# A change to a kernel

A Trainium2 kernel in raw Bass. Each change is traced through the code before it is run; then its result is given, and at the end why.

## The inputs

From the reference program:

~~~python
kernel_name = 'mk_decoder_postln_d1_seqx_r8_f3f241'
~~~

The reference program's inputs, by name, type and shape:

~~~text
x: float32 [4, 256, 256]
ctx_2048: float32 [4, 256, 256]
L0_attn_Wq: float32 [256, 256]
L0_attn_bq: float32 [256]
L0_attn_Wk: float32 [256, 64]
L0_attn_bk: float32 [64]
L0_attn_Wv: float32 [256, 64]
L0_attn_bv: float32 [64]
L0_attn_Wo: float32 [256, 256]
L0_attn_bo: float32 [256]
L0_xattn_w: float32 [256]
L0_xattn_u: float32 [256]
L0_ffn_gate_w: float32 [256, 8]
L0_ffn_up_w: float32 [256, 1024]
L0_ffn_down_w: float32 [1024, 256]
L0_ffn_expert_weight: float32 [256, 256]
L0_ffn_ln_gamma: float32 [256]
L0_ffn_ln_beta: float32 [256]
~~~

## The kernel

This version passes the check below. Parts that the changes do not touch are left out, as marked.

~~~python
import concourse.bass as bass
from concourse import mybir
from contextlib import ExitStack
import numpy as np
def decoder_layer(nc, x, x_cols, ctx_cols, w_qk, w_post, up_w, down_w, out):
    fp32, bf16 = mybir.dt.float32, mybir.dt.bfloat16
    ALU = mybir.AluOpType
    ACT = mybir.ActivationFunctionType
    AX = mybir.AxisListType.X
    B, T, D = out.shape
    P = 128
    TT = T // P
    CT = D // P
    HD = 8
    KVD = 64
    NG = KVD // HD
    REP = D // KVD
    GS = 4
    NSET = NG // GS
    HS = GS * REP
    PARTS = 3
    HT = 2
    HALF = P // HT
    HH = HS // HT
    JH = GS // HT
    BLOCKS = [(0, 0), (0, 1), (1, 0), (0, 2), (1, 1), (2, 0)]
    SCALE = float(np.float32(1.0) / np.sqrt(np.float32(HD)))
    NI = 8
    NE = 8
    EPS = 1e-5
    NEG = -1e38
    ONE_PAIR = 1.0 + 2.0 ** -9 - 2.0 ** -16
    UNITS = 16
    PERIOD = TT * UNITS
    GROUPS = TT * B
    CHUNKS = [(b, (h,)) for b in range(B) for h in range(TT)]
    NC = len(CHUNKS)
    WIDE = sum(b < B - 1 for b, tiles in CHUNKS)
    PAIRING = 15
    AT = {
# ... lines 41 to 184 left out
        "down0_3": (675, -1, 1064, -1, 1215, -1, 1299, -1),
        "h3": (687, 845, 1077, 1120, 1221, 1284, 1312, 1340),
        "expert1": (-1, 688, -1, 992, -1, 1252, -1, 1301),
        "st2": (689, 866, 1086, 1123, 1263, 1291, 1313, 1341),
        "tp1": (-1, 709, -1, 993, -1, 1253, -1, 1323),
        "eo1": (-1, 721, -1, 1018, -1, 1256, -1, 1324),
        "down1_0": (-1, 792, -1, 1078, -1, 1272, -1, 1322),
        "down1_1": (-1, 822, -1, 1092, -1, 1279, -1, 1328),
        "down1_2": (-1, 823, -1, 1109, -1, 1280, -1, 1329),
        "down1_3": (-1, 835, -1, 1110, -1, 1281, -1, 1336),
        "var2": (868, 899, 1087, 1124, 1264, 1309, 1314, 1342),
        "pow2": (896, 952, 1088, 1133, 1265, 1315, 1320, 1343),
        "nor2": (912, 973, 1093, 1197, 1277, 1316, -1, -1),
        "h4": (927, 1056, 1151, 1198, 1278, 1318, 1333, 1345),
        "st3": (977, 1057, 1188, 1237, 1302, 1330, 1334, 1346),
        "var3": (984, 1058, 1189, 1239, 1303, 1331, 1335, 1347),
        "pow3": (1039, 1059, 1190, 1240, 1304, 1332, 1338, 1348),
        "nor3": (1040, 1066, 1219, 1282, 1305, 1337, 1339, 1350),
        "store": (1049, 1258, 1273, 1283, 1327, 1344, 1349, 1351),
    }
    WARM = 8
    TICKS = range(max(max(v) for v in AT.values()) + 1)
    SQ_POOL = ()
    LOAD_AFTER = (0, 0, 0, 0, 0, 12, 24, 0, 0, 40, 0, 0, 0, 0)
    PARCELS = ((0,), (1,))
    NP = len(PARCELS)
    SCORE_MAX, SCORE_EXP, MAX_OF, EXP_OF = ({tick: n for n, tick in enumerate(AT[name])}
                                            for name in ("score_max", "score_exp", "max", "exp"))
    def before(p, batches=1):
        return max([q + 1 for q in range(p) if CHUNKS[q][0] <= CHUNKS[p][0] - batches
                    and set(CHUNKS[q][1]) & set(CHUNKS[p][1])], default=0)
    def chunk_of(b, tile):
        return next(p for p, (batch, tiles) in enumerate(CHUNKS) if batch == b and tile in tiles)
    def columns_of(p):
        tiles = CHUNKS[p][1]
        return slice(tiles[0] * P, (tiles[-1] + 1) * P)
    def width(p):
        return P * len(CHUNKS[p][1])
    def up_count(p):
        return NI * width(p) // (2 * T)
    DOWN_PARTS = 4
    ectx = ExitStack()
    with ectx:
        def sb(name, shape, dt=fp32):
            return ectx.enter_context(nc.sbuf_tensor(name, shape, dt))
        def ps(name, shape, dt=fp32):
            return ectx.enter_context(nc.psum_tensor(name, shape, dt))
        def sem(name):
            return ectx.enter_context(nc.semaphore(name))
        def flat(ap):
            return ap.rearrange("p a b -> p (a b)")
# ... lines 236 to 238 left out
        down_sb = sb("down_sb", [P, NI, D])
        def columns(packed, at, n):
            return packed[:, at:at + n]
        KV_COLS = CT * 2 * KVD + NSET + 1
        wkv_cols = columns(qk_sb, 0, CT * 2 * KVD).rearrange("p (c n) -> p c n", c=CT)
# ... lines 244 to 248 left out
        VECS = CT * (2 * D + NE)
# ... lines 250 to 254 left out
        ident = sb("ident", [P, P])
        ident_bf = sb("ident_bf", [P, P], bf16)
        minus_half = sb("minus_half", [P, TT])
        x_in = [sb(f"x_in{b}", [P, TT, D]) for b in range(B)]
# ... lines 259 to 263 left out
        k_rest, v_t = [kv[0:KVD] for kv in kv_rest], [kv[KVD:2 * KVD] for kv in kv_rest]
        q_rows = [sb(f"q_rows{b}", [P, NSET, HH, T], bf16) for b in range(B)]
        k_rows = [sb(f"k_rows{b}", [P, NSET * JH, T], bf16) for b in range(B)]
        sel_q = flat(up_sb[:, :, :]).bitcast(bf16)[:, 0:PARTS * P * HD].rearrange("p (a x i r) -> p a x i r", a=PARTS, x=HH, r=HD)
        sel_k = flat(down_sb[:, :, :]).bitcast(bf16)[0:KVD, 0:PARTS * KVD * HD] \
            .rearrange("p (a x i r) -> p a x i r", a=PARTS, x=NSET * JH, r=HD)
        one_row = sb("one_row", [P, 1])
        v_cols = [sb(f"v_cols{b}", [P, TT * NSET, GS * 32 + HS]) for b in range(B)]
# ... lines 272 to 275 left out
        max_t = sb("max_t", [P, NSET, P], bf16)
        probs = [sb(f"probs{i}", [P, REP * P]) for i in range(8)]
        heads_t = [sb(f"heads_t{i}", [P, REP * P]) for i in range(2)]
        inv_sum = sb("inv_sum", [P, NSET, REP * GS])
        att = sb("att", [P, TT, CT, P])
        att_t = sb("att_t", [P, CT, T])
# ... lines 282 to 291 left out
        q_rest = [q_rest_first[:, :, :], q_rest_first[:, :, :], wgt[:, 0], wgt[:, 1]]
        new_v = sb("new_v", [P, 2, CT, T])
        y_num = sb("y_num", [P, CT, T])
        y_den = sb("y_den", [P, CT, T])
        y_inv = sb("y_inv", [P, CT, T])
        y_t = sb("y_t", [P, CT, T])
        h2 = sb("h2", [P, TT, D])
        x2 = [sb(f"x2_{i}", [P, TT, D]) for i in range(2)]
        x2_beta = [sb(f"x2_beta{i}", [P, TT, D]) for i in range(2)]
        x2_t = sb("x2_t", [P, CT, T])
        top8 = sb("top8", [P, TT, 8])
        route = sb("route", [P, TT])
        expert_out = sb("expert_out", [P, TT, D])
        relu_t = [sb(f"relu_t{i}", [P, 2 * T]) for i in range(2)]
        inner_t = sb("inner_t", [P, NI, T])
        h3 = sb("h3", [P, TT, D])
        y_out = sb("y_out", [P, TT, D])
        stats = [sb(f"stats{i}", [P, TT, 6]) for i in range(4)]
        mean_var = [sb(f"mean_var{i}", [P, TT, 2]) for i in range(4)]
        var_eps = [sb(f"var_eps{i}", [P, TT]) for i in range(4)]
        rstd = [sb(f"rstd{i}", [P, TT]) for i in range(4)]
        neg_mean = [sb(f"neg_mean{i}", [P, TT]) for i in range(4)]
        offset = [sb(f"offset{i}", [P, TT]) for i in range(4)]
        ps_max = [ps(f"ps_max{i}", [P, 2, T]) for i in range(2)]
        ps_exp = [ps(f"ps_exp{i}", [P, REP * P]) for i in range(2)]
        ps_heads = [ps(f"ps_heads{i}", [P, REP * P]) for i in range(2)]
        ps_a = ps("ps_a", [P, 2 * T])
        ps_b = ps("ps_b", [P, 2 * T])
        ps_a_bf = ps_a[:, 0:T].bitcast(bf16)
        def by_class(name):
            return sem(f"{name}_early"), sem(f"{name}_last")
        s_wkv = sem("s_wkv")
        s_wq = sem("s_wq")
        s_w_post = sem("s_w_post")
        s_up = sem("s_up")
        s_down = sem("s_down")
        s_x = [sem(f"s_x_in{b}") for b in range(B)]
        s_xt = [sem(f"s_xt{b}") for b in range(B)]
        s_ctx = [sem(f"s_ctx_in{b}") for b in range(B)]
        s_warm = sem("s_warm")
        s_ident = sem("s_ident")
        s_ones = sem("s_ones")
        s_const = sem("s_const")
        s_zeros = sem("s_zeros")
        s_q0_zero = sem("s_q0_zero")
        s_a = sem("s_a")
        s_a_read = sem("s_a_read")
        s_ffn = [sem(f"s_ffn{i}") for i in range(6)]
        s_ffn_read = [sem(f"s_ffn_read{i}") for i in range(6)]
        s_q0 = sem("s_q0")
        s_k1, s_krest, s_k2, s_k3 = sem("s_k1"), sem("s_krest"), sem("s_k2"), sem("s_k3")
        s_q1, s_qrest, s_q2, s_q3 = ([sem(f"s_{n}_{g}") for g in range(NSET)] for n in ("q1", "qrest", "q2", "q3"))
        s_rows = [[sem(f"s_rows{b}_{g}") for g in range(NSET)] for b in range(B)]
        s_sel_zero, s_sel_q, s_sel_k, s_one_row = sem("s_sel_zero"), sem("s_sel_q"), sem("s_sel_k"), sem("s_one_row")
        s_ksel, s_krow0, s_qsel, s_qrow0 = sem("s_ksel"), sem("s_krow0"), sem("s_qsel"), sem("s_qrow0")
        s_krows = [sem(f"s_krows{b}") for b in range(B)]
        s_max_mm = sem("s_max_mm")
        s_max = sem("s_max")
        s_mparts = [sem(f"s_mparts{n}") for n in range(NP)]
        s_mrows = [[sem(f"s_mrows{i}_{g}") for g in range(NSET)] for i in range(3)]
        s_exp_mm = sem("s_exp_mm")
        s_exp = sem("s_exp")
        s_pv = sem("s_pv")
        s_heads, s_headst, s_att = sem("s_heads"), sem("s_headst"), sem("s_att")
        s_xbo = sem("s_xbo")
        s_var = [sem(f"s_var{k}") for k in range(4)]
        s_negmean = [sem(f"s_negmean{k}") for k in range(4)]
        s_rstd = [sem(f"s_rstd{k}") for k in range(4)]
        s_offset = [sem(f"s_offset{k}") for k in range(4)]
        s_x1 = by_class("s_x1")
        s_delta = [sem(f"s_delta{c}") for c in range(CT)]
        s_arg = [sem(f"s_arg{i}") for i in range(2)]
        s_wgt = [sem(f"s_wgt{i}") for i in range(2)]
        s_newv = [sem(f"s_newv{i}") for i in range(2)]
        s_den = sem("s_den")
        s_num = sem("s_num")
        s_yden = by_class("s_yden")
        s_ynum = sem("s_ynum")
        s_ylog = sem("s_ylog")
        s_yinv = sem("s_yinv")
        s_yunit = by_class("s_yunit")
        s_yraw = by_class("s_yraw")
        s_y = sem("s_y")
        s_x2 = by_class("s_x2")
        s_x2b = sem("s_x2b")
        s_route = [sem(f"s_route{i}") for i in range(TT)]
        s_relu = sem("s_relu")
        s_inner = sem("s_inner")
# ... lines 380 to 385 left out
        def heads_of(v):
            return v[:, :, 0:GS * 32].rearrange("p x (j d) -> p x j d", d=32)
        def in_order(steps):
            return sorted((step for step in steps if AT[step[0]][step[1]] >= 0), key=lambda step: AT[step[0]][step[1]])
        A_BY = in_order([(name, b) for name in ("k", "q0", "q1", "v") for b in range(B)
# ... lines 391 to 393 left out
        A_USE = {use: i for i, use in enumerate(A_BY)}
        def a_done(engine, use):
            engine.wait_ge(s_a_read, A_USE[use] + 1)
        def a_filled(engine, use):
            engine.wait_ge(s_a, A_USE[use] + 1)
        def maxima_of(i):
            tile = 1 - (i - PAIRING) % 4 // JH
            k = sum(1 - (m - PAIRING) % 4 // JH == tile for m in range(i))
            return k // 4, JH * tile + k // 2 % 2, k % 2
        def first_step(use):
            name, p = use
            return (f"up{2 * int(name[1])}" if name[0] == "u" else f"{name}_0" if name[0] == "d" else name), p
        ffn_banks = [ps_b[:, :], flat(ps_max[0][:, :, :]), flat(ps_max[1][:, :, :]), ps_exp[0][:, :], ps_exp[1][:, :],
                     ps_heads[0][:, :]]
        def ffn_bank(name, p):
            if p < WIDE:
                return 0
            if name.startswith("u"):
                return 3 + int(name[1:]) % 2
            return {"expert0": 1, "expert1": 2, "down0": 0, "down1": 5}[name]
        FFN_USES = [(name, p) for p in range(NC)
                    for name in [f"expert{i}" for i in CHUNKS[p][1]] + [f"u{u}" for u in range(up_count(p))]
                    + [f"down{i}" for i in CHUNKS[p][1]]]
        FFN_USE = {}
# ... lines 418 to 421 left out
        def ffn_filled(engine, name, p):
            engine.wait_ge(s_ffn[ffn_bank(name, p)], FFN_USE[name, p] + 1)
        def ffn_read(engine, name, p):
            engine.wait_ge(s_ffn_read[ffn_bank(name, p)], FFN_USE[name, p] + 1)
        def down_part(p, i):
            k = ffn_bank(f"down{i}", p)
            return ffn_banks[k][:, i * D:i * D + D] if p < WIDE else ffn_banks[k][:, 0:D]
        def ups_before(p):
            return sum(up_count(q) for q in range(p))
        def downs_read(engine, p):
            for i in CHUNKS[p][1]:
                ffn_read(engine, f"down{i}", p)
        def stores(p, i):
            return sum(CHUNKS[q][1][0] == i for q in range(p))
        def stored(engine, p):
            i = CHUNKS[p][1][0]
            engine.wait_ge(s_store[i], 16 * stores(p + 1, i))
        def chunk_done(engine, sems, p):
            engine.wait_ge(sems[p >= WIDE], p + 1 - WIDE * (p >= WIDE))
        def routes_before(p, i):
            return sum(i in CHUNKS[q][1] for q in range(p))
        def units_up_to(s, sets):
            return UNITS * s + max(i for i in range(UNITS) if maxima_of(i)[0] in sets) + 1
        def of_sets(tile, sets):
            return tile[:, sets[0]:sets[-1] + 1]
        def row_block(rows, r):
            return rows[r::HD]
        def q_row_copies(engine, b, g, qp, among=range(PARTS)):
            for r, block in enumerate(BLOCKS):
                if block[0] == qp and block[1] in among:
                    engine.dma_start(row_block(q_rows[b][:, g], r), q_parts[b % 2][:, qp, g, :]) \
                        .then_inc(s_rows[b][g], 16)
        def k_row_copies(engine, b, kp):
            for r, block in enumerate(BLOCKS):
                if block[1] == kp:
                    engine.dma_start(row_block(k_rows[b][:, :, :], r), k_parts[b % 2][:, kp, :]) \
                        .then_inc(s_krows[b], 16)
        def rows_of_part(side, part):
            return [r for r, block in enumerate(BLOCKS) if block[side] == part]
        def runs(rows):
            return [rows[0:2], rows[2:]] if len(rows) > 2 else [rows]
        def picked(ap, rows):
            return ap[:, :, :, rows[0]:rows[-1] + 1:max(rows[-1] - rows[0], 1)]
        def selector(engine_copy, sel, side, n, heads, done):
            for part in range(PARTS):
                for rows in runs(rows_of_part(side, part)):
                    if rows:
                        src = ident[0:n, 0:n].rearrange("p (i x r) -> p x i r", x=heads, r=1)
                        engine_copy(picked(sel[:, part], rows),
                                    src.broadcast_to([n, heads, n // heads, len(rows)])).then_inc(done, 1)
        SEL_COPIES = sum(len([r for r in runs(rows_of_part(0, part)) if r]) for part in range(PARTS))
        k_banks = [ps_b, ps_exp[1]]
        q_banks = [ps_exp[0], ps_heads[0], ps_b, ps_exp[1]]
        def q_bank(b, g):
            return ps_heads[g][:, 0:T] if b == 0 else ps_a[:, 0:T]
        block = ectx.enter_context(nc.Block())
        @block.sync
        def _(sp):
            def load(j):
                tiles = ((x_t[1], x_cols[1], s_xt[1]), (x_t[2], x_cols[2], s_xt[2]), (x_t[3], x_cols[3], s_xt[3]),
                         (x_in[0], x[0], s_x[0]), (ctx_t[0], ctx_cols[0], s_ctx[0]),
                         (post_sb, w_post, s_w_post), (up_sb, up_w, s_up), (x_in[1], x[1], s_x[1]), (ctx_t[1], ctx_cols[1], s_ctx[1]),
                         (down_sb, down_w, s_down), (x_in[2], x[2], s_x[2]), (ctx_t[2], ctx_cols[2], s_ctx[2]),
                         (x_in[3], x[3], s_x[3]), (ctx_t[3], ctx_cols[3], s_ctx[3]))
                dst, src, done = tiles[j]
                if j == 3:
                    sp.wait_ge(s_rows[0][1], 16 * len(BLOCKS))
                if LOAD_AFTER[j]:
                    sp.wait_ge(s_max, LOAD_AFTER[j])
                sp.dma_start(dst[:] if len(dst.shape) == 2 else flat(dst[:, :, :]), src).then_inc(done, 16)
            sp.dma_start(flat(x_t[0][:, :, :]), x_cols[0]).then_inc(s_xt[0], 16)
            sp.dma_start(qk_sb[:, KV_COLS:], w_qk[:, KV_COLS:]).then_inc(s_wq, 16)
            for tick in TICKS:
# ... lines 495 to 512 left out
                for s in range(GROUPS):
                    b, h = s // TT, s % TT
                    for n, sets in enumerate(PARCELS):
                        if AT[f"mc{n}"][s] == tick:
                            a_done(sp, (f"m{n}", s))
                            for g in sets:
                                sp.dma_start(row_block(q_rows[b][:, g, :, h * P:h * P + P], len(BLOCKS)),
                                             max_t[:, g, :]).then_inc(s_mrows[s % 3][g], 16)
                for p, (b, tiles) in enumerate(CHUNKS):
# ... lines 522 to 528 left out
            for i in range(TT):
                sp.wait_ge(s_store[i], 16 * stores(NC, i))
        @block.tensor
        def _(pe):
            def open_a(use):
                if A_USE[use] >= 1:
                    a_done(pe, A_BY[A_USE[use] - 1])
            def open_ffn(name, p):
                k, n = ffn_bank(name, p), FFN_USE[name, p]
                if n >= 1:
                    pe.wait_ge(s_ffn_read[k], n)
                elif k in (1, 2):
                    pe.wait_ge(s_max, UNITS * GROUPS)
                elif k in (3, 4):
                    pe.wait_ge(s_exp, UNITS * GROUPS)
                elif k == 5:
                    pe.wait_ge(s_att, GROUPS - 1)
            def transposes(src, p):
                n = width(p)
                for c in range(CT):
                    for k, i in enumerate(CHUNKS[p][1]):
                        last = nc.tensor.transpose(ps_a[:, c * n + k * P:c * n + k * P + P],
                                                   src[:, i, c * P:c * P + P], ident[:, :])
                last.then_inc(s_a, 1)
            def maxima_unit(s, i):
                n, b, h = UNITS * s + i, s // TT, s % TT
                g, j, half = maxima_of(i)
                at, jj = HALF * (j // JH), j % JH
                if b == 0:
                    if h == 0 and i % 8 == 0:
                        pe.wait_ge(s_krow0, g + 1)
                    if h == 0 and g == 0:
                        pe.wait_ge(s_qrow0, 2 * jj + half + 1)
                elif h == 0 and i == 0:
                    pe.wait_ge(s_krows[b], 16 * len(BLOCKS))
                if h == 0 and i % 8 == 0 and (b >= 1 or g >= 1):
                    pe.wait_ge(s_rows[b][g], 16 * len(BLOCKS))
                if n >= 2:
                    pe.wait_ge(s_max, n - 1)
                for r in range(2):
                    last = nc.tensor.matmul(ps_max[n % 2][:, r, :],
                                            q_rows[b][at:at + HALF, g, REP * jj + 2 * half + r, h * P:h * P + P],
                                            k_rows[b][at:at + HALF, JH * g + jj, :], start=True, stop=True)
                last.then_inc(s_max_mm, 1)
            def exp_unit(s, i):
                n, b, h = UNITS * s + i, s // TT, s % TT
                g, kt, j = i // 8, (i // 4) % 2, i % 4
                at, jj = HALF * (j // JH), j % JH
                if i % 8 == 0:
                    pe.wait_ge(s_mrows[s % 3][g], 16 * (s // 3 + 1))
                if n >= 2:
                    pe.wait_ge(s_exp, n - 1)
                nc.tensor.matmul(ps_exp[n % 2][:, :], k_rows[b][at:at + HALF, JH * g + jj, kt * P:kt * P + P],
                                 q_rows[b][at:at + HALF, g, REP * jj:REP * jj + REP, h * P:h * P + P],
                                 start=True, stop=True).then_inc(s_exp_mm, 1)
            def pv_group(s, i):
                n, b = 4 * s + i, s // TT
                g, kt = i // 2, i % 2
                if s % TT == 0 and i == 0:
                    a_done(pe, ("v", b))
                pe.wait_ge(s_exp, 4 * n + 4)
                if i == 0 and s < 2:
                    pe.wait_ge(s_qrest[s], 1)
                if i == 0 and s >= 2:
                    pe.wait_ge(s_att, s - 1)
                for j in range(GS):
                    at = (NSET * kt + g) * (GS * 32 + HS) + 32 * j - HS * g
                    last = nc.tensor.matmul(ps_heads[s % 2][32 * j:32 * j + 32, :], flat(v_cols[b][:, :, :])[:, at:at + 32],
                                            probs[(4 * n + j) % 8][:, :], start=(i == 0), stop=(i == 2 * NSET - 1))
                last.then_inc(s_pv, 1)
            def idle_matmul(src):
                nc.tensor.matmul(ps_exp[0][:, :], src[:, 0:P], src[:, 0:P].rearrange("p (a t) -> p a t", a=1)
                                 .broadcast_to([P, REP, P]), start=True, stop=True)
            pe.wait_ge(s_warm, 1)
            for i in range(WARM):
                idle_matmul(flat(max_t[:, :, :]))
            pe.wait_ge(s_ident, 2)
            for tick in TICKS:
                n = SCORE_EXP.get(tick)
                if n is not None:
                    exp_unit(n // UNITS, n % UNITS)
                n = SCORE_MAX.get(tick)
                if n is not None:
                    maxima_unit(n // UNITS, n % UNITS)
                for kp, done in enumerate((s_k1, s_k2, s_k3)):
                    if AT["ksel"][kp] == tick:
                        pe.wait_ge(done, 1)
                        if kp == 0:
                            pe.wait_ge(s_sel_k, SEL_COPIES)
                        for x in range(NSET * JH):
                            ins = nc.tensor.matmul(k_banks[x // 2][:, x % 2 * T:x % 2 * T + T],
                                                   sel_k[:, kp, x].rearrange("p i r -> p (i r)"), k_parts[0][:, kp, :],
                                                   start=(kp == 0 and x % 2 == 0),
                                                   stop=(kp == PARTS - 1 and x % 2 == 1))
                            if kp == PARTS - 1 and x % 2 == 1:
                                ins.then_inc(s_ksel, 1)
                for x, bank in enumerate(q_banks):
                    for qp, done in enumerate((s_q1, s_q2, s_q3)):
                        if AT[f"qsel{x}"][qp] == tick:
                            pe.wait_ge(done[0], 1)
                            if x == 0 and qp == 0:
                                pe.wait_ge(s_sel_q, SEL_COPIES)
                            if x == 1 and qp == 0:
                                pe.wait_ge(s_qrest[0], 1)
                            if x >= 2 and qp == 0:
                                pe.wait_ge(s_krow0, x - 1)
                            for y in range(2):
                                ins = nc.tensor.matmul(bank[:, y * T:y * T + T], sel_q[:, qp, 2 * x + y].rearrange("p i r -> p (i r)"),
                                                       q_parts[0][:, qp, 0, :],
                                                       start=(qp == 0 and y == 0), stop=(qp == PARTS - 1 and y == 1))
                            if qp == PARTS - 1:
                                ins.then_inc(s_qsel, 1)
                if tick in AT.get("idle", ()):
                    idle_matmul(ident_bf)
                for b in range(B):
                    if AT["k"][b] == tick:
                        if b == 0:
                            pe.wait_ge(s_wkv, 16)
                        open_a(("k", b))
                        pe.wait_ge(s_xt[b], 16)
                        for c in range(CT):
                            last = nc.tensor.matmul(ps_a[:, 0:T], wkv_cols[:, c, :], x_t[b][:, c, :],
                                                    start=(c == 0), stop=(c == CT - 1))
                        last.then_inc(s_a, 1)
                    for g in range(NSET):
                        if AT[f"q{g}"][b] == tick:
                            if b == 0:
                                pe.wait_ge(s_wq, 16)
                            else:
                                open_a((f"q{g}", b))
                            pe.wait_ge(s_xt[b], 16)
                            for c in range(CT):
                                last = nc.tensor.matmul(q_bank(b, g), wq_cols[:, c, g * P:g * P + P],
                                                        x_t[b][:, c, :], start=(c == 0), stop=(c == CT - 1))
                            last.then_inc(s_q0 if b == 0 else s_a, 1)
                    if AT["v"][b] == tick:
                        open_a(("v", b))
                        a_done(pe, ("k", b))
                        for i in range(TT):
                            last = nc.tensor.transpose(ps_a[:, i * KVD:i * KVD + KVD], v_t[b % 2][:, i * P:i * P + P],
                                                       ident[KVD:P, KVD:P])
                        last.then_inc(s_a, 1)
                for s in range(GROUPS):
                    for n, sets in enumerate(PARCELS):
                        if AT[f"m{n}"][s] == tick:
                            open_a((f"m{n}", s))
                            pe.wait_ge(s_mparts[n], s + 1)
                            for g in sets:
                                last = nc.tensor.transpose(ps_a_bf[:, g * P:g * P + P],
                                                           maxima_hi[s % 2][:, g].rearrange("p u a h -> p (u a h)"),
                                                           ident_bf[:, :])
                            last.then_inc(s_a, 1)
                    for i in range(2 * NSET):
                        if AT[f"pv{i}"][s] == tick:
                            pv_group(s, i)
                    if AT["ht"][s] == tick:
                        pe.wait_ge(s_heads, s + 1)
                        for r in range(REP):
                            last = nc.tensor.transpose(ps_heads[s % 2][:, r * P:r * P + P],
                                                       heads_t[s % 2][:, r * P:r * P + P], ident[:, :])
                        last.then_inc(s_headst, 1)
                for p, (b, tiles) in enumerate(CHUNKS):
                    n = width(p)
                    if AT["att"][p] == tick:
                        open_a(("att", p))
                        pe.wait_ge(s_att, TT * b + tiles[-1] + 1)
                        for c in range(CT):
                            for k, i in enumerate(tiles):
                                last = nc.tensor.transpose(ps_a[:, c * n + k * P:c * n + k * P + P], att[:, i, c, :],
                                                           ident[:, :])
                        last.then_inc(s_a, 1)
                    if AT["op"][p] == tick:
# ... lines 701 to 704 left out
                        for k, i in enumerate(tiles):
                            for c in range(CT):
                                last = nc.tensor.matmul(ps_a[:, k * D:k * D + D], att_t[:, c, i * P:i * P + P],
                                                        wo_sb[:, c, :], start=(c == 0), stop=(c == CT - 1))
                        last.then_inc(s_a, 1)
# ... lines 710 to 713 left out
                    if AT["yt"][p] == tick:
                        open_a(("yt", p))
                        pe.wait_ge(s_y, p + 1)
                        for k, i in enumerate(tiles):
                            for c in range(CT):
                                last = nc.tensor.transpose(ps_a[:, k * D + c * P:k * D + c * P + P],
                                                           y_t[:, c, i * P:i * P + P], ident[:, :])
                        last.then_inc(s_a, 1)
# ... lines 722 to 725 left out
                    for i in tiles:
                        if AT[f"expert{i}"][p] == tick:
# ... lines 728 to 730 left out
                            for c in range(CT):
                                last = nc.tensor.matmul(ffn_banks[k][:, 0:D + NE], x2_t[:, c, i * P:i * P + P],
                                                        expert_sb[:, c, :], start=(c == 0), stop=(c == CT - 1))
                            last.then_inc(s_ffn[k], 1)
# ... lines 735 to 770 left out
        def _(act):
            def evacuate(use, dst):
                a_filled(act, use)
                nc.scalar.activation(dst, ps_a[:, 0:CT * width(use[1])].rearrange("p (c t) -> p c t", c=CT),
                                     ACT.Copy).then_inc(s_a_read, 1)
            def affine(dst, src, k, i):
                return nc.scalar.activation(dst, src, ACT.Identity, scale=rstd[k][:, i:i + 1],
                                            bias=offset[k][:, i:i + 1])
            def normalise(k, p, src, dst, done):
                act.wait_ge(s_offset[k], p + 1)
                for i in CHUNKS[p][1]:
                    last = affine(dst[:, i, :], src[:, i, :], k, i)
                last.then_inc(done, 1)
# ... lines 784 to 788 left out
            for tick in TICKS:
# ... lines 790 to 796 left out
                for x in range(2):
                    if AT["kev"][x] == tick:
                        act.wait_ge(s_ksel, x + 1)
                        act.wait_ge(s_one_row, 1)
                        nc.scalar.activation(flat(k_rows[0][:, 2 * x:2 * x + 2, :]), k_banks[x][:, :],
                                             ACT.Identity, bias=one_row[:, 0:1]).then_inc(s_krow0, 1)
                for x in range(4):
                    if AT["qev"][x] == tick:
                        act.wait_ge(s_qsel, x + 1)
                        nc.scalar.activation(flat(q_rows[0][:, 0, 2 * x:2 * x + 2, :]), q_banks[x][:, :],
                                             ACT.Copy).then_inc(s_qrow0, 1)
                for b in range(B):
                    if AT["kv"][b] == tick:
# ... lines 810 to 944 left out
        def _(gp):
            npool = [0]
            def own(ins):
                ins.then_inc(s_pool, 1)
                npool[0] += 1
                gp.wait_ge(s_pool, npool[0])
# ... lines 951 to 953 left out
            gp.wait_ge(s_ident, 1)
            gp.tensor_copy(ident_bf[:], ident[:]).then_inc(s_ident, 1)
            for i in range(2):
                gp.memset(maxima[i][:, :, :, PARTS:HD], 0.0).then_inc(s_zeros, 1)
            own(gp.memset(v_cols[0][:], 0.0))
            gp.memset(heads_of(v_cols[0])[:, :, :, HD:HD + 1], 1.0).then_inc(s_const, 1)
            def bonus():
                gp.wait_ge(s_w_post, 16)
                gp.tensor_tensor(bonus_decay[:, 0, :], decay_sb[:, :], bonus_sb[:, :], ALU.add).then_inc(s_const, 1)
                gp.wait_ge(s_const, B + 5)
                gp.tensor_scalar(bonus_decay[:, 1, :], bonus_decay[:, 0, :], -1.0, None, ALU.mult).then_inc(s_const, 1)
                gp.wait_ge(s_const, B + 6)
            for tick in TICKS:
                for b in range(1, B):
                    if AT["clear_k"][b] == tick:
                        gp.memset(flat(k_rows[b][:, :, :]).bitcast(fp32), ONE_PAIR).then_inc(s_ones, 1)
                    if AT["clear_q"][b] == tick:
                        gp.memset(q_rows[b][:].rearrange("p g h t -> p (g h t)").bitcast(fp32), 0.0).then_inc(s_ones, 1)
                    if AT["clear_v"][b] == tick:
                        own(gp.memset(v_cols[b][:], 0.0))
# ... lines 974 to 1023 left out
                                if part < PARTS - 1:
                                    own(ins)
                            ins.then_inc(s_mparts[n], 1)
                for p, (b, tiles) in enumerate(CHUNKS):
                    cols, n = columns_of(p), width(p)
                    ti = slice(tiles[0], tiles[-1] + 1)
                    if AT["xbo"][p] == tick:
                        if p == 0:
                            bonus()
                        gp.wait_ge(s_x[b], 16)
                        if before(p):
                            chunk_done(gp, s_x1, before(p) - 1)
                        for i in tiles:
                            last = gp.tensor_tensor(h1[:, i, :], x_in[b][:, i, :], bo_sb[:, :], ALU.add)
                        last.then_inc(s_xbo, 1)
                    for k in range(4):
                        if AT[f"pow{k}"][p] == tick:
                            gp.wait_ge(s_var[k], p + 1)
                            gp.tensor_tensor(rstd[k][:, ti], var_eps[k][:, ti], minus_half[:, ti],
                                             ALU.pow).then_inc(s_rstd[k], 1)
                            if p < WIDE:
                                gp.wait_ge(s_negmean[k], p + 1)
                                gp.wait_ge(s_rstd[k], p + 1)
                                gp.tensor_tensor(offset[k][:, ti], neg_mean[k][:, ti], rstd[k][:, ti],
                                                 ALU.mult).then_inc(s_offset[k], 1)
                    for half in range(2):
                        if AT[f"nv{half}"][p] == tick and (half == 1 or p < WIDE):
                            gp.wait_ge(s_ctx[b], 16)
                            gp.wait_ge(s_wgt[half], p + 1)
                            if half == 0 and before(p):
                                gp.wait_ge(s_num, before(p))
                            gp.tensor_tensor(new_v[:, half, :, cols], wgt[:, 1 + 2 * half, :, cols], ctx_t[b][:, :, cols],
                                             ALU.mult).then_inc(s_newv[half], 1)
                    if AT["yd0"][p] == tick and p < WIDE:
                        gp.wait_ge(s_den, p + 1)
                        gp.wait_ge(s_wgt[1], p + 1)
                        if before(p):
                            gp.wait_ge(s_y, before(p))
                        own(gp.tensor_tensor(y_den[:, :, cols], wgt[:, 2, :, cols], den[:, :, cols], ALU.mult))
                    if AT["yd1"][p] == tick and p < WIDE:
                        gp.tensor_tensor(y_den[:, :, cols], y_den[:, :, cols], wgt[:, 3, :, cols],
                                         ALU.add).then_inc(s_yden[p >= WIDE], 1)
                    if AT["yn0"][p] == tick:
                        gp.wait_ge(s_num, p + 1)
                        gp.wait_ge(s_wgt[1], p + 1)
                        if before(p):
                            gp.wait_ge(s_y, before(p))
                        own(gp.tensor_tensor(y_num[:, :, cols], wgt[:, 2, :, cols], num[:, :, cols], ALU.mult))
                    if AT["yn1"][p] == tick:
                        gp.wait_ge(s_newv[1], p + 1)
                        gp.tensor_tensor(y_num[:, :, cols], y_num[:, :, cols], new_v[:, 1, :, cols],
                                         ALU.add).then_inc(s_ynum, 1)
                    if AT["unit"][p] == tick and p < WIDE:
                        gp.wait_ge(s_yinv, p + 1)
                        chunk_done(gp, s_yden, p)
                        gp.tensor_tensor(y_den[:, :, cols], y_den[:, :, cols], y_inv[:, :, cols],
                                         ALU.mult).then_inc(s_yunit[p >= WIDE], 1)
                    if AT["raw"][p] == tick and p < WIDE:
                        gp.wait_ge(s_yinv, p + 1)
                        gp.wait_ge(s_ynum, p + 1)
                        gp.tensor_tensor(y_num[:, :, cols], y_num[:, :, cols], y_inv[:, :, cols],
                                         ALU.mult).then_inc(s_yraw[p >= WIDE], 1)
                    per_bank = NI // up_count(p)
                    for u in range(up_count(p)):
                        if AT[f"sq{u}"][p] == tick and p in SQ_POOL:
# ... lines 1089 to 1094 left out
                            gp.tensor_tensor(inner_t[:, per_bank * u:per_bank * (u + 1), cols], src, src,
                                             ALU.mult).then_inc(s_inner, 1)
                    if AT["x2b"][p] == tick:
                        chunk_done(gp, s_x2, p)
# ... lines 1099 to 1103 left out
                    if AT["h4"][p] == tick and p < WIDE:
                        gp.wait_ge(s_h3n, p + 1)
                        own(gp.tensor_tensor(h3[:, ti, :], h3[:, ti, :],
                                             gamma_sb[:, :].rearrange("p (i c) -> p i c", i=1)
                                             .broadcast_to([P, len(tiles), D]), ALU.mult))
                        gp.wait_ge(s_x2b, p + 1)
                        gp.tensor_tensor(h3[:, ti, :], h3[:, ti, :], x2_beta[b % 2][:, ti, :], ALU.add).then_inc(s_h4[p >= WIDE], 1)
        @block.vector
        def _(dve):
            nvec = [0]
            nc.vector.memset(flat(max_t[:, :, :]), 0.0).then_inc(s_warm, 1)
            def own(ins):
                ins.then_inc(s_vec, 1)
                nvec[0] += 1
            def settle():
                dve.wait_ge(s_vec, nvec[0])
            def statistics(k, p, src):
                for i in CHUNKS[p][1]:
                    own(nc.vector.bn_stats(stats[k][:, i, :], src[:, i, :]))
            def variance(k, p):
                tiles = CHUNKS[p][1]
                ti = slice(tiles[0], tiles[-1] + 1)
                settle()
                for i in tiles:
                    own(nc.vector.bn_aggr(mean_var[k][:, i, :], stats[k][:, i, :]))
                settle()
                nc.vector.tensor_scalar(var_eps[k][:, ti], mean_var[k][:, ti, 1], EPS, None,
                                        ALU.add).then_inc(s_var[k], 1)
                if p < WIDE:
                    nc.vector.tensor_scalar(neg_mean[k][:, ti], mean_var[k][:, ti, 0], -1.0, None,
                                            ALU.mult).then_inc(s_negmean[k], 1)
            def normalise(k, p, src, dst, done):
                dve.wait_ge(s_rstd[k], p + 1)
                for i in CHUNKS[p][1]:
                    last = nc.vector.tensor_scalar(dst[:, i, :], src[:, i, :], mean_var[k][:, i, 0:1],
                                                   rstd[k][:, i:i + 1], ALU.subtract, ALU.mult)
                last.then_inc(done, 1)
            def scan_from(state, c, p, start):
                t0 = columns_of(p).start
                return start if t0 == 0 else state[:, c, t0:t0 + 1]
            nc.vector.memset(sel_q.rearrange("p a x i r -> p (a x i r)"), 0.0).then_inc(s_sel_zero, 1)
            own(nc.vector.memset(sel_k.rearrange("p a x i r -> p (a x i r)"), 0.0))
            dve.wait_ge(s_ident, 1)
            settle()
            selector(nc.vector.tensor_copy, sel_k, 1, KVD, NSET * JH, s_sel_k)
            nc.vector.tensor_reduce(one_row[:, :], ident[:, :].rearrange("p (i r) -> p r i", r=HD)[:, len(BLOCKS):len(BLOCKS) + 1, :],
                                    AX, ALU.max).then_inc(s_one_row, 1)
            nc.vector.memset(q_rows[0][:, 1], 0.0).then_inc(s_q0_zero, 1)
            for tick in TICKS:
                n = MAX_OF.get(tick)
                if n is not None:
                    s, i = n // UNITS, n % UNITS
                    g, j, half = maxima_of(i)
                    dve.wait_ge(s_max_mm, n + 1)
                    if i == 0 and s >= 2:
                        for k in range(NP):
                            a_filled(dve, (f"m{k}", s - 2))
                    at = REP * (j % JH) + 2 * half
                    nc.vector.tensor_reduce(maxima[s % 2][:, g, j // JH, 0, at:at + 2], ps_max[n % 2][:, :, :], AX,
                                            ALU.max, negate=True).then_inc(s_max, 1)
                if AT["kr"][0] == tick:
                    dve.wait_ge(s_wkv, 16)
# ... lines 1166 to 1182 left out
                for b in range(B):
                    if b == 0 and AT["vc"][0] == tick:
                        a_filled(dve, ("k", 0))
                        nc.vector.tensor_scalar(v_t[0], ps_a[KVD:2 * KVD, 0:T], bkv_sb[KVD:2 * KVD, 0:1], None,
                                                ALU.add).then_inc(s_a_read, 1)
                    if AT["vb"][b] == tick:
# ... lines 1189 to 1193 left out
                for s in range(GROUPS):
                    for n, sets in enumerate(PARCELS):
# ... lines 1196 to 1206 left out
                        if s == 0 and AT[f"mt{n}"][s] == tick:
                            a_filled(dve, (f"m{n}", s))
                            at = slice(sets[0] * P, (sets[-1] + 1) * P)
                            nc.vector.tensor_copy(flat(max_t[:, :, :])[:, at], ps_a_bf[:, at]).then_inc(s_a_read, 1)
                    if AT["hn"][s] == tick:
                        b, h = s // TT, s % TT
# ... lines 1213 to 1220 left out
                        nc.vector.tensor_tensor(
                            att[:, h, :, :].rearrange("p g (x d) -> p g x d", d=HD), view[:, :, :, 0:HD],
                            inv_sum[:, :, :].rearrange("p g (x d) -> p g x d", d=1)
                            .broadcast_to([P, NSET, REP * GS, HD]), ALU.mult).then_inc(s_att, 1)
                for p, (b, tiles) in enumerate(CHUNKS):
                    cols, n = columns_of(p), width(p)
                    ti = slice(tiles[0], tiles[-1] + 1)
                    t0 = cols.start
                    if AT["h1"][p] == tick:
                        a_filled(dve, ("op", p))
                        dve.wait_ge(s_xbo, p + 1)
                        if before(p):
                            chunk_done(dve, s_x1, before(p) - 1)
                        nc.vector.tensor_tensor(flat(h1[:, ti, :]), ps_a[:, 0:len(tiles) * D], flat(h1[:, ti, :]),
                                                ALU.add).then_inc(s_a_read, 1)
                    if AT["st0"][p] == tick:
# ... lines 1237 to 1301 left out
                    if AT["unit"][p] == tick and p >= WIDE:
                        dve.wait_ge(s_yinv, p + 1)
                        chunk_done(dve, s_yden, p)
                        nc.vector.tensor_tensor(y_den[:, :, cols], y_den[:, :, cols], y_inv[:, :, cols],
                                                ALU.mult).then_inc(s_yunit[p >= WIDE], 1)
                    if AT["raw"][p] == tick and p >= WIDE:
                        dve.wait_ge(s_yinv, p + 1)
                        dve.wait_ge(s_ynum, p + 1)
                        nc.vector.tensor_tensor(y_num[:, :, cols], y_num[:, :, cols], y_inv[:, :, cols],
                                                ALU.mult).then_inc(s_yraw[p >= WIDE], 1)
                    if AT["y"][p] == tick:
                        chunk_done(dve, s_yunit, p)
# ... lines 1314 to 1316 left out
                        nc.vector.scalar_tensor_tensor(y_t[:, :, cols], y_den[:, :, cols], 2.0, y_num[:, :, cols],
                                                       ALU.subtract, ALU.mult, reverse0=True).then_inc(s_y, 1)
                    if AT["h2"][p] == tick:
                        a_filled(dve, ("yt", p))
# ... lines 1321 to 1360 left out
                    if AT["h4"][p] == tick and p >= WIDE:
# ... lines 1362 to 1365 left out
                        nc.vector.scalar_tensor_tensor(h3[:, i, :], h3[:, i, :], rstd[2][:, i:i + 1],
                                                       x2_beta[b % 2][:, i, :], ALU.mult, ALU.add).then_inc(s_h4[p >= WIDE], 1)
                    if AT["st3"][p] == tick:
                        chunk_done(dve, s_h4, p)
# ... lines 1370 to 1375 left out
INPUTS = ["x", "x_cols", "ctx_cols", "w_qk", "w_post", "up_w", "down_w"]
def by_rows(w):
    return w.reshape(-1, 128, w.shape[1]).transpose(1, 0, 2).reshape(128, -1)
def to_all(v):
    return np.broadcast_to(v, (128, v.shape[0]))
def by_channel(a):
    b, t, d = a.shape
    return a.reshape(b, t, d // 128, 128).transpose(0, 3, 2, 1).reshape(b, 128, -1)
# ... lines 1384 to 1406 left out
def kernel(**inputs):
# ... lines 1408 to 1413 left out
    for name in INPUTS:
        a = np.ascontiguousarray(laid[name])
        arrays[f"in_{name}"] = a
        args.append(nc.dram_tensor(f"in_{name}", a.shape, mybir.dt.from_np(a.dtype), kind="ExternalInput").ap())
    args.append(nc.dram_tensor("out_y", shape, mybir.dt.float32, kind="ExternalOutput").ap())
# ... lines 1419 to 1422 left out
~~~

## The check

Each version is built for the chip and then run in the instruction-level simulator with its race detector on. The run must end, and the outputs must be finite and agree with the reference within bounds. A version can fail by a data race, a semaphore race, a deadlock, NaN or inf, wrong values, a read of memory that it has not written, or a refusal by the build. The simulator fills memory that was never written with NaN and refuses most reads of bytes that still belong to an earlier tile.

## Change 1, to the kernel above

~~~diff
--- before.py
+++ after.py
@@ -203,6 +203,7 @@
         "store": (1049, 1258, 1273, 1283, 1327, 1344, 1349, 1351),
     }
     WARM = 8
+    RAMP = range(3, 14)
     TICKS = range(max(max(v) for v in AT.values()) + 1)
     SQ_POOL = ()
     LOAD_AFTER = (0, 0, 0, 0, 0, 12, 24, 0, 0, 40, 0, 0, 0, 0)
@@ -310,7 +311,6 @@
         mean_var = [sb(f"mean_var{i}", [P, TT, 2]) for i in range(4)]
         var_eps = [sb(f"var_eps{i}", [P, TT]) for i in range(4)]
         rstd = [sb(f"rstd{i}", [P, TT]) for i in range(4)]
-        neg_mean = [sb(f"neg_mean{i}", [P, TT]) for i in range(4)]
         offset = [sb(f"offset{i}", [P, TT]) for i in range(4)]
         ps_max = [ps(f"ps_max{i}", [P, 2, T]) for i in range(2)]
         ps_exp = [ps(f"ps_exp{i}", [P, REP * P]) for i in range(2)]
@@ -355,7 +355,6 @@
         s_heads, s_headst, s_att = sem("s_heads"), sem("s_headst"), sem("s_att")
         s_xbo = sem("s_xbo")
         s_var = [sem(f"s_var{k}") for k in range(4)]
-        s_negmean = [sem(f"s_negmean{k}") for k in range(4)]
         s_rstd = [sem(f"s_rstd{k}") for k in range(4)]
         s_offset = [sem(f"s_offset{k}") for k in range(4)]
         s_x1 = by_class("s_x1")
@@ -596,6 +595,13 @@
                     last = nc.tensor.matmul(ps_heads[s % 2][32 * j:32 * j + 32, :], flat(v_cols[b][:, :, :])[:, at:at + 32],
                                             probs[(4 * n + j) % 8][:, :], start=(i == 0), stop=(i == 2 * NSET - 1))
                 last.then_inc(s_pv, 1)
+            def keep_busy(i):
+                j = maxima_of(i)[1]
+                at = HALF * (j // JH)
+                pe.wait_ge(s_krow0, 1)
+                pe.wait_ge(s_qrow0, 2)
+                nc.tensor.matmul(ps_exp[0][:, :], k_rows[0][at:at + HALF, 0, 0:P],
+                                 q_rows[0][at:at + HALF, 0, 0:REP, 0:P], start=True, stop=True)
             def idle_matmul(src):
                 nc.tensor.matmul(ps_exp[0][:, :], src[:, 0:P], src[:, 0:P].rearrange("p (a t) -> p a t", a=1)
                                  .broadcast_to([P, REP, P]), start=True, stop=True)
@@ -610,6 +616,8 @@
                 n = SCORE_MAX.get(tick)
                 if n is not None:
                     maxima_unit(n // UNITS, n % UNITS)
+                    if n in RAMP:
+                        keep_busy(n % UNITS)
                 for kp, done in enumerate((s_k1, s_k2, s_k3)):
                     if AT["ksel"][kp] == tick:
                         pe.wait_ge(done, 1)
@@ -638,8 +646,6 @@
                                                        start=(qp == 0 and y == 0), stop=(qp == PARTS - 1 and y == 1))
                             if qp == PARTS - 1:
                                 ins.then_inc(s_qsel, 1)
-                if tick in AT.get("idle", ()):
-                    idle_matmul(ident_bf)
                 for b in range(B):
                     if AT["k"][b] == tick:
                         if b == 0:
@@ -1042,10 +1048,9 @@
                             gp.tensor_tensor(rstd[k][:, ti], var_eps[k][:, ti], minus_half[:, ti],
                                              ALU.pow).then_inc(s_rstd[k], 1)
                             if p < WIDE:
-                                gp.wait_ge(s_negmean[k], p + 1)
                                 gp.wait_ge(s_rstd[k], p + 1)
-                                gp.tensor_tensor(offset[k][:, ti], neg_mean[k][:, ti], rstd[k][:, ti],
-                                                 ALU.mult).then_inc(s_offset[k], 1)
+                                gp.tensor_scalar(offset[k][:, ti], mean_var[k][:, ti, 0], rstd[k][:, ti], -1.0,
+                                                 ALU.mult, ALU.mult).then_inc(s_offset[k], 1)
                     for half in range(2):
                         if AT[f"nv{half}"][p] == tick and (half == 1 or p < WIDE):
                             gp.wait_ge(s_ctx[b], 16)
@@ -1129,9 +1134,6 @@
                 settle()
                 nc.vector.tensor_scalar(var_eps[k][:, ti], mean_var[k][:, ti, 1], EPS, None,
                                         ALU.add).then_inc(s_var[k], 1)
-                if p < WIDE:
-                    nc.vector.tensor_scalar(neg_mean[k][:, ti], mean_var[k][:, ti, 0], -1.0, None,
-                                            ALU.mult).then_inc(s_negmean[k], 1)
             def normalise(k, p, src, dst, done):
                 dve.wait_ge(s_rstd[k], p + 1)
                 for i in CHUNKS[p][1]:
~~~

### Trace

1. Hunks in diff order.
   - `RAMP = range(3, 14)` is a new constant naming maxima units n = 3 to 13.
   - The four `neg_mean` tiles and four `s_negmean` semaphores are removed.
   - `keep_busy(i)` is added on PE. It waits on `s_krow0` and `s_qrow0`, reads `k_rows[0]` and `q_rows[0]`, and writes the bank `ps_exp[0]`. It increments nothing.
   - The call follows `maxima_unit` for n in `RAMP`.
   - The optional `idle_matmul(ident_bf)` inside the tick loop is removed.
   - On the Pool queue, `offset[k]` now comes from `mean_var[k][:, ti, 0]` and `rstd[k][:, ti]` through `tensor_scalar`.
   - On the Vector queue, the `neg_mean` write and its increment are removed.

2. Shapes of `keep_busy`. `ps_exp` is `[P, REP * P]`. The attention constants fit REP = 4, so its output is 512 fp32, which is 2 KiB or one bank. HS = 16 and HH = 8, so `q_rows[0][at:at + HALF, 0, 0:REP, 0:P]` is 64 partitions by 4 by 128. `k_rows[0][at:at + HALF, 0, 0:P]` is 64 by 128. Both operands are bf16 in SBUF and start at partition 0 or 64. These are the forms `exp_unit` uses, and the tile start agrees with the operand start. One matmul fits one bank, so the operands are legal.

3. Are the operand bytes written before the first call? `kev` x = 0 writes `k_rows[0][:, 0:2, :]` and increments `s_krow0`, so the wait for 1 covers slot 0. `qev` x writes `q_rows[0][:, 0, 2 * x:2 * x + 2, :]`, so x = 0 and x = 1 fill heads 0 to 3. `pe.wait_ge(s_qrow0, 2)` covers both, as ACT issues the copies against `s_qsel` counts 1 and 2. Later copies x = 2, 3 and the set-1 row DMAs touch other slots. The max rows (row 6 of each 8) are later written by the `mc0` DMA to `q_rows[b][:, 0, ...]`, at partitions that `keep_busy` reads; step 6 takes that up.

4. Can the waits hang? From `maxima_of` with PAIRING = 15, the tiles for i = 0 to 7 are 1, 0, 0, 1, 1, 0, 0, 1. Unit 0 already waits `s_krow0 >= 1`. Unit 2 has tile 0, k = 1, half = 1 and waits `s_qrow0 >= 2*0+1+1 = 2`. Unit 3 is the first RAMP trip, so both new waits are already met in PE order. No cycle arises.

5. Does `ps_exp[0]` still hold something wanted? `q_banks[0]` is `ps_exp[0]`, filled by `qsel0` and read by `qev` x = 0. Its read is complete when `s_qrow0` reaches 2. `k_banks[1]` and `q_banks[3]` are `ps_exp[1]`, which is not touched. The warm-up matmuls precede on PE. The later `exp_unit` n = 0 has `start=True` and overwrites the scratch on the same queue; the Trainium skill's PSUM page says matmuls start and complete in program order, and that `first_mm` clears the bits of its bank. No scratch sum survives. FFN reuse of this bank waits for every `s_exp`.

6. Can exp units be live during RAMP? `keep_busy` has no `s_exp` wait. Set 0 is complete after unit 7, and PARCELS sends sets separately, so exp unit 0 could in principle be dispatched before unit 13. If its tick came at or before unit 13's, a later scratch matmul could overwrite `ps_exp[0]` while ACT reads it, and the `mc0` DMA could write rows being read. The deciding ticks `AT["score_exp"]`, `AT["score_max"]` and `AT["mc0"]` are in the lines left out. Before exp 0 come the parts, the transpose `m0`, the `mt0` copy and the row DMA, whose fixed cost is about 2 µs by the skill's DMA page. One unit's 512-column reduce is about 0.66 µs, so six units last about 4 µs. The bound at 14 rather than 16 is compatible with an end placed ahead of the exp stream. This stays open, without printed evidence of a fault.

7. DMA against the operand read, more narrowly. `mc0` for s = 0 writes columns 0 to 127 of `q_rows[0][:, 0]`, at partitions 6, 14 and so on. The maxima units of set 0 also read those rows, but they end at unit 7, and their completion reaches the DMA through `s_max` and the parts chain. Scratch matmuls for n = 7 to 13 are not in that chain by `s_max`. If `m0` is issued on PE after unit 13, its `s_a` increment closes the order: `mt0` waits `a_filled`, and `mc0` waits `a_done`. If `m0` comes earlier, nothing printed orders the DMA after the later scratch reads. The tick is left out, so this carries real weight against a pass.

8. Row tiles into one bank. Unit 4 has `at` = 64 and unit 5 has `at` = 0, and both scratch matmuls write `ps_exp[0]`. The skill's PSUM page warns that writes from different row tiles to one bank and quadrant can collide. Between them stand two 256-column matmuls of unit 5 on row tile 0, after `pe.wait_ge(s_max, 4)`. That wait is not a completion wait for scratch 4. Those 512 columns and the Vector pace usually space the two, but no semaphore does. Queue order holds for start and completion. Whether the detector treats row tiles as unordered cannot be read from the printed lines.

9. The offset on Pool. `gp.wait_ge(s_var[k], p + 1)` stands before the pow. The `var_eps` write that raises it follows `settle()` after `bn_aggr`, so `mean_var` has landed. `rstd` is read after `gp.wait_ge(s_rstd[k], p + 1)`, which also covers Pool's own write. With single-tile chunks `ti` has width 1, so `rstd[k][:, ti]` is `[P, 1]`, a legal pointer scalar beside an immediate; all are fp32 in SBUF. The value (mean × rstd) × −1 equals the old (−mean) × rstd exactly.

10. Is `mean_var` overwritten too early? The next write for the same tile is `bn_aggr` of p + 2. The old `neg_mean` write came in the same `variance` call, with only Vector self-waits between them. For `p + 2 < WIDE`, any cross-engine order that protected Pool's old read was therefore established before `bn_aggr`. For k = 0, `h1` waits `chunk_done(dve, s_x1, before(p) - 1)`, and `s_x1` follows ACT's wait on `s_offset`. For the other k the waits are partly left out, but for `p + 2 < WIDE` the same argument holds.

11. Removals. `s_negmean` has no remaining printed wait, and the idle matmul carried no semaphore. SBUF use falls.

12. Forecast: the printed operands, counts and values close. The riskiest new access is the scratch write to `ps_exp[0]`; `pe.wait_ge(s_qrow0, 2)` closes it on the early side, and the tick order, unseen, must close it against exp 0 and `mc0`. A pass is the likelier result; a data race, from step 7 or step 8, is the alternative.

Verdict before the run: it passes the check (chance of passing: 60 in 100).

### Result

The version failed with a data race.

~~~text
PsumBankConflict: PSUM bank conflict (core 0): PE WRITE(ps_exp0) and the earlier PE WRITE(ps_exp0) both use PSUM bank 2, partitions 0-31, and nothing orders them: the earlier instruction is PE instruction #62 and engine PE is only synchronized with PE instructions through #56. PSUM collision: two Tensor Engine matmuls from different row tiles (stationary operands at SBUF partitions 64 and 0, tiling mode 64x128) write the same PSUM bank quadrant (partitions 0-127 and 0-127) without ordering. The PE array runs different row tiles of one tiling mode concurrently; on trn2 this is NRT error 1004 (PSUM_COLLISION) at 4 or more fp32 columns per matmul and silently wrong sums at 1-2 columns.
Prior Instruction I-346 :  PE Matmult wait:S[s_qrow0]>=2 out=[dt.float32@ps_exp0_set:[[512, 128], [1, 512]]] in=[dt.bfloat16@q_rows0_set+262144:[[4096, 64], [256, 4], [1, 128]], dt.bfloat16@k_rows0_set+65536:[[1024, 64], [1, 128]]] start_tensor_calc=True stop_tensor_calc=True tile_size=(64, 128) tile_position=(64, 0) 
Current Instruction I-353 :  PE Matmult wait:S[s_qrow0]>=2 out=[dt.float32@ps_exp0_set:[[512, 128], [1, 512]]] in=[dt.bfloat16@q_rows0_set:[[4096, 64], [256, 4], [1, 128]], dt.bfloat16@k_rows0_set:[[1024, 64], [1, 128]]] start_tensor_calc=True stop_tensor_calc=True tile_size=(64, 128) tile_position=(0, 0) 
~~~

## Trying a fix

Step 8 found this: instructions I-346 (row tile 64) and I-353 (row tile 0) are its scratch matmuls into `ps_exp[0]`, bank 2; PE is synchronized only through #56, not #62. Setting `at` from `maxima_of(i)` caused it. A repair must keep every scratch matmul on one row tile.

~~~diff
--- before.py
+++ after.py
@@ -596,11 +596,9 @@
                                             probs[(4 * n + j) % 8][:, :], start=(i == 0), stop=(i == 2 * NSET - 1))
                 last.then_inc(s_pv, 1)
-            def keep_busy(i):
-                j = maxima_of(i)[1]
-                at = HALF * (j // JH)
+            def keep_busy():
                 pe.wait_ge(s_krow0, 1)
                 pe.wait_ge(s_qrow0, 2)
-                nc.tensor.matmul(ps_exp[0][:, :], k_rows[0][at:at + HALF, 0, 0:P],
-                                 q_rows[0][at:at + HALF, 0, 0:REP, 0:P], start=True, stop=True)
+                nc.tensor.matmul(ps_exp[0][:, :], k_rows[0][0:HALF, 0, 0:P],
+                                 q_rows[0][0:HALF, 0, 0:REP, 0:P], start=True, stop=True)
             def idle_matmul(src):
                 nc.tensor.matmul(ps_exp[0][:, :], src[:, 0:P], src[:, 0:P].rearrange("p (a t) -> p a t", a=1)
@@ -618,5 +616,5 @@
                     maxima_unit(n // UNITS, n % UNITS)
                     if n in RAMP:
-                        keep_busy(n % UNITS)
+                        keep_busy()
                 for kp, done in enumerate((s_k1, s_k2, s_k3)):
                     if AT["ksel"][kp] == tick:
~~~

All scratch writes now use row tile 0, where queue order suffices. Exp unit 0 is on that tile too; unit 2, on tile 64 and the same bank, waits for `s_exp` of unit 0, which follows them all. No count or space changes. The ticks left out still decide whether `mc0` or exp unit 0 overlaps the last scratch matmuls; that order of steps 6 and 7 is the remaining risk, possibly hidden by the first fault. Chance of passing: 82 in 100.

The patched version failed with a data race.

~~~text
RaceCondition: Single-core race (core 0)
WRITE(q_rows0) without proper synchronization with prior op READ(q_rows0) which is PE instruction #83, but this WRITE is only synchronized with PE instructions through #80. The current op is SDMA packets on HWDGE queue of SP (qSPDynamicHW) engines 0,1,2,3,4,5,6,7,8,9,10,11,12,13,14,15 (#11 on engine 0).
Prior Instruction I-394 :  PE Matmult wait:S[s_qrow0]>=2 out=[dt.float32@ps_exp0_set:[[512, 128], [1, 512]]] in=[dt.bfloat16@q_rows0_set:[[4096, 64], [256, 4], [1, 128]], dt.bfloat16@k_rows0_set:[[1024, 64], [1, 128]]] start_tensor_calc=True stop_tensor_calc=True tile_size=(64, 128) tile_position=(0, 0) 
[cut]
~~~

### A second try, on top of the first

The first try cured the bank conflict; the race that steps 6 and 7 left open now shows. The write to `q_rows0` on the SP queue waits through PE #80, while scratch matmul I-394, PE #83, reads the same bytes. The writer is likely the `mc0` DMA of s = 0: it writes columns 0 to 127 of set 0, rows 6, 14 and so on, and `keep_busy` reads `0:P`. Its chain ends at transpose `m0`, after which scratch matmuls still follow. Columns `P:2 * P` are filled by the same `qev` copies. Their writer, `mc0` of s = 1, needs maxima of units from 16 on, hence follows unit 13 through PE order, `s_a` and `s_a_read`. The same slip on `ps_exp[0]`, against exp unit 0, needs the scratch to stop at the first exp tick.

~~~diff
--- before.py
+++ after.py
@@ -600,5 +600,5 @@
                 pe.wait_ge(s_qrow0, 2)
                 nc.tensor.matmul(ps_exp[0][:, :], k_rows[0][0:HALF, 0, 0:P],
-                                 q_rows[0][0:HALF, 0, 0:REP, 0:P], start=True, stop=True)
+                                 q_rows[0][0:HALF, 0, 0:REP, P:2 * P], start=True, stop=True)
             def idle_matmul(src):
                 nc.tensor.matmul(ps_exp[0][:, :], src[:, 0:P], src[:, 0:P].rearrange("p (a t) -> p a t", a=1)
@@ -615,5 +615,5 @@
                 if n is not None:
                     maxima_unit(n // UNITS, n % UNITS)
-                    if n in RAMP:
+                    if n in RAMP and tick < min(SCORE_EXP):
                         keep_busy()
                 for kp, done in enumerate((s_k1, s_k2, s_k3)):
~~~

The scratch reads and the `mc0` write of s = 0 now touch disjoint columns, as the maxima units of s = 1 already do in the passing kernel. Row tile 0 stays, and the tick test keeps every scratch write ahead of exp unit 0 in PE order. Waits, counts and space are unchanged. The test may drop some late scratch matmuls if the exp stream starts early. The remaining risk is a further hidden fault, such as the Pool offset of the same change. Chance of passing: 88 in 100.

The patched version passed the check.

The patched version passes, on the simulator and not on a chip. Fixed rows and columns `P:2 * P` cure the two reported faults. The scratch loses its alternating row halves and perhaps late matmuls. "A repair must keep every scratch matmul on one row tile" is too strict: a completion wait between the row tiles would also order them. "needs the scratch to stop at the first exp tick" is unproven: no run reported scratch against exp unit 0. The named `mc0` writer and the need for units from 16 on rest on left-out lines.

## Why change 1 failed

Two rules decide the case. The Trainium skill's PSUM page says that different row tiles may not access one PSUM bank at the same time and that software must order them. Before the change, `pe.wait_ge(s_max, n - 1)` and `pe.wait_ge(s_exp, n - 1)` gave that order on the score banks. `keep_busy` had no such wait between its row halves and increments nothing.

The second rule concerns a write after a read: a DMA may overwrite matmul operands only after a wait that covers the matmul's completion. The maxima of s = 0 and set 0 come before the chain that leads through `m0` and `mt0` to `mc0`. A scratch matmul queued after `m0` is outside that chain, and PE queue order cannot bring it in.

A chip is at risk too: the PSUM page measured error 1004 at four or more columns. Whether the two scratch matmuls overlap in time there was not run.

The trace in hindsight. Step 8 found the conflict on `ps_exp[0]` and saw that "no semaphore does" space the two matmuls. It then set "Queue order holds for start and completion" and Vector's pace against the fault, and said that the detector's treatment of row tiles could not be read. The missing order could be read: `keep_busy` has no `then_inc`, `pe.wait_ge(s_max, n - 1)` reaches only unit n - 2, and the PSUM page excepts row tiles.

Step 5 leaned on the same queue order for the handover to `exp_unit`. That order serves for one row tile, but does not by itself exclude a collision between different ones.

Step 7 was right to suspect the row DMA into columns 0 to 127. The run after the first try reported an unordered SP-queue write to `q_rows0` after a scratch read, and the patched version reads `P:2 * P` instead. Step 12 wrote that "the printed operands, counts and values close" and forecast a pass over both open points. The printed operands did not close: they showed two row tiles writing one bank with no completion wait between them. Step 6's fear of a live exp unit 0 was not shown by any run.

To carry over. Check also that each later writer of its operands waits for the completion of the added read, or for something ordered after that completion.
